# A change to a kernel

A Trainium2 kernel in raw Bass. Each change is traced through the code before it is run; then its result is given, and at the end why.

## The inputs

The reference program's inputs, by name, type and shape:

~~~text
L0_attn_x: float32 [16, 512, 128]
L0_attn_Wq: float32 [128, 128]
L0_attn_bq: float32 [128]
L0_attn_Wk: float32 [128, 128]
L0_attn_bk: float32 [128]
L0_attn_Wv: float32 [128, 128]
L0_attn_bv: float32 [128]
L0_attn_Wo: float32 [128, 128]
L0_attn_bo: float32 [128]
L0_ffn_g1: float32 [128]
L0_ffn_Wq: float32 [128, 128]
L0_ffn_Wdkv: float32 [128, 64]
L0_ffn_Wuk: float32 [64, 128]
L0_ffn_Wuv: float32 [64, 128]
L0_ffn_Wo: float32 [128, 128]
L0_ffn_g2: float32 [128]
L0_ffn_gate_w: float32 [128, 8]
L0_ffn_w1: float32 [8, 128, 256]
L0_ffn_w2: float32 [8, 256, 128]
L1_attn_Wq: float32 [128, 128]
L1_attn_bq: float32 [128]
L1_attn_Wk: float32 [128, 128]
L1_attn_bk: float32 [128]
L1_attn_Wv: float32 [128, 128]
L1_attn_bv: float32 [128]
L1_attn_Wo: float32 [128, 128]
L1_attn_bo: float32 [128]
L1_attn_rel_emb: float32 [511, 8]
L1_ffn_centroid: float32 [8, 128]
L1_ffn_Wg: float32 [8, 128, 342]
L1_ffn_bg: float32 [8, 342]
L1_ffn_W1: float32 [8, 128, 342]
L1_ffn_b1: float32 [8, 342]
L1_ffn_W2: float32 [8, 342, 128]
L1_ffn_b2: float32 [8, 128]
~~~

## The kernel

This version passes the check below. Parts that the changes do not touch are left out, as marked.

~~~python
from contextlib import ExitStack
import concourse.bass as bass
from concourse import mybir
F32 = mybir.dt.float32
BF16 = mybir.dt.bfloat16
ALU = mybir.AluOpType
ACT = mybir.ActivationFunctionType
AX = mybir.AxisListType
# ... lines 9 to 14 stand in the diff
    F0 = dram["L0_ffn_w1"].shape[2]
# ... lines 16 to 22 left out
    SCALE = float(DH) ** -0.5
# ... lines 24 to 35 stand in the diff
            return ctx.enter_context(nc.sbuf_tensor(name, shape, dt))
        def sem(name):
            return ctx.enter_context(nc.semaphore(name))
# ... lines 39 to 62 left out
        ident = sb("ident", [P, P])
# ... lines 64 to 69 left out
        sel_c = sb("sel_c", [P, 2, P], BF16)
        rev = sb("rev", [P, NT, E])
        power = sb("power", [P, 2, NT * E])
        rel_stack = sb("rel_stack", [P, 2 * T], BF16)
# ... lines 74 to 81 stand in the diff
        tmp = sb("tmp", [P, NT, D])
        xn_t = sb("xn_t", [P, T])
        h_t = sb("h_t", [P, T])
        c_t = sb("c_t", [LAT, T])
# ... lines 86 to 91 stand in the diff
        o_t["rel"] = o_t["mla"]
# ... lines 93 to 95 left out
        rstd = sb("rstd", [P, NT])
# ... lines 97 to 111 stand in the diff
        crow = sb("crow", [P, P], BF16)
        crow_mid = sb("crow_mid", [2, P])
        hid_a = probs[:, 0:3 * T].rearrange("p (n t) -> p n t", n=3)
        hid_b = probs[:, 3 * T:6 * T].rearrange("p (n t) -> p n t", n=3)
        hid_c = probs[:, 6 * T:9 * T].rearrange("p (n t) -> p n t", n=3)
# ... lines 117 to 123 stand in the diff
        s_load = sem("weights_loaded")
# ... lines 125 to 131 left out
        s_pow = sem("powers_done")
        s_gs = sem("power_inputs_ready")
# ... lines 134 to 138 left out
        s_proj = {a: sem("qk_projected_" + a) for a in ATT}
        s_vproj = {a: sem("v_projected_" + a) for a in ATT}
        s_lat = sem("latent_projected")
        s_ct = sem("c_t_copied")
        s_qkf = {a: sem("qk_copied_" + a) for a in ATT}
# ... lines 144 to 150 stand in the diff
        s_cp = {a: sem("max_split_" + a) for a in ("win", "mla")}
        s_sh = {a: sem("shift_rows_loaded_" + a) for a in ("win", "mla")}
        s_st = {a: sem("scores_t_" + a) for a in ("win", "mla")}
        s_ex = {a: sem("probs_ready_" + a) for a in ATT}
        s_pv = {a: sem("pv_done_" + a) for a in ATT}
        s_or = {a: sem("o_raw_copied_" + a) for a in ATT}
        s_ort = {a: sem("o_raw_transposed_" + a) for a in ATT}
        s_on = {a: sem("o_normalised_" + a) for a in ATT}
        s_ot = {a: sem("o_transposed_" + a) for a in ATT}
        s_otc = {a: sem("o_t_copied_" + a) for a in ATT}
# ... lines 161 to 171 left out
        s_wp = {0: sem("combine_split_0"), 1: sem("combine_split_1")}
# ... lines 173 to 181 left out
        s_dist = sem("squared_distance")
# ... lines 183 to 189 stand in the diff
        s_rc = sem("rel_max_over_keys")
        s_rct = sem("rel_max_row_transposed")
        s_rcs = sem("rel_max_split")
        s_rsh = sem("rel_scores_shifted")
        s_link2 = sem("rel_vector_chain")
# ... lines 195 to 211 left out
            loads.append((wd[:, e, :, :], dram["L1_ffn_W2"][e].rearrange("(c p) d -> p c d", p=CW)))
# ... lines 213 to 218 stand in the diff
            tail = NREL - 256
            relx = probs[0:DH, 0:1024]
            sp.dma_start(relx[:, 0:256], rel_t[:, tail:NREL]).then_inc(s_relx, 16)
            sp.dma_start(relx[:, 256:256 + NREL], rel_t).then_inc(s_relx, 16)
            with nc.allow_non_contiguous_dma(reason="one row repeated, and short biases"):
                for dst, src in bias_loads:
                    sp.dma_start(dst.rearrange("p e c -> p (e c)"), src).then_inc(s_load, 16)
                for dst, src in loads:
                    sp.dma_start(dst, src).then_inc(s_load, 16)
# ... lines 228 to 233 left out
            sp.wait_ge(s_rel_sp, 48)
            for n in range(2):
                for s, p in enumerate((0, 1, 2, 0, 1, 0)):
                    sp.dma_start(rel_stack[64 * n + DH * s:64 * n + DH * s + DH, n:2 * T],
                                 rel_d[p][:, 0:2 * T - n]).then_inc(s_rel_ld, 16)
            sp.wait_ge(s_load, NLOAD)
            sp.wait_ge(s_vset, 3)
            sp.wait_ge(s_out, 16)
            with sp.Fori(0, B) as i:
# ... lines 243 to 282 stand in the diff
        @block.gpsimd
        def _(pool):
            made = [0]
            def done(ins):
                made[0] += 1
                ins.then_inc(s_const, 1)
# ... lines 289 to 313 left out
            for n in range(2):
                keep(sel_c[:], ALU.not_equal, 1.0, -32 * n, [[-1, 2], [0, P]], 1)
                after()
# ... lines 317 to 328 stand in the diff
                return nc.scalar.activation(out, in_, ACT.Identity, bias=bias, scale=scale)
            act.wait_ge(s_load, NLOAD)
            act.wait_ge(s_vset, 3)
            with act.Fori(0, B) as i:
                def copy_qk(a, qbank, kbank, bq, bks):
                    if a != "win":
                        act.wait_ge(s_parts[{"mla": "win", "rel": "mla"}[a]], i * 2 + 2)
                    act.wait_ge(s_proj[a], i * 2 + 1)
                    ident_of(q_f[:], PS[:, qbank, :], bias=bq).then_inc(s_qkf[a], 1)
                    act.wait_ge(s_proj[a], i * 2 + 2)
                    ident_of(k_f[:], PS[:, kbank, :], bias=bks, scale=SCALE).then_inc(s_qkf[a], 1)
                act.wait_ge(s_tr, i * 3 + 1)
                ident_of(xn_t[:], PS[:, 0, :]).then_inc(s_xnt, 1)
                act.wait_ge(s_tr, i * 3 + 2)
                ident_of(h_t[:], PS[:, 1, :], scale=col["L0_ffn_g1"][:, 0:1]).then_inc(s_xnt, 1)
                act.wait_ge(s_lat, i + 1)
                ident_of(c_t[:], PS[0:LAT, 6, :]).then_inc(s_ct, 1)
                copy_qk("win", 2, 3, col["L0_attn_bq"][:, 0:1], bk0s[:, 0:1])
                copy_qk("mla", 5, 7, 0.0, 0.0)
                for n in range(H // 2):
                    if n >= 4 and n % 2 == 0:
                        act.wait_ge(s_pv["win"], i * 4 + n // 2 - 1)
                    act.wait_ge(s_st["win"], i * (H // 2) + n + 1)
# ... lines 352 to 354 left out
                    nc.scalar.activation(p2[:, :, 0:3 * WQ], PS[:, b:b + 2, 0:3 * WQ], ACT.Exp)
                    nc.scalar.activation(p2[:, :, 3 * WQ:3 * WQ + P],
                                         PS[:, b + 2, 0:2 * P].rearrange("p (r c) -> p r c", r=2),
                                         ACT.Exp).then_inc(s_ex["win"], 1)
                act.wait_ge(s_pv["win"], i * 4 + 4)
                for h in range(H):
                    if h >= 8 and h % 4 == 0:
                        act.wait_ge(s_pv["mla"], i * 4 + h // 4 - 1)
                    act.wait_ge(s_st["mla"], i * H + h + 1)
                    b = 3 * (h % 2)
                    o = (h // 4) % 2 * 5120 + (h % 4) * 1280
                    nc.scalar.activation(probs[:, o:o + 1280],
                                         PS[:, b:b + 3, :].rearrange("p b c -> p (b c)")[:, 0:1280],
                                         ACT.Exp).then_inc(s_ex["mla"], 1)
# ... lines 369 to 373 left out
                nc.scalar.activation(tc[:, 5], tc[:, 4], ACT.Exp).then_inc(s_ge[0], 1)
# ... lines 375 to 381 left out
                ident_of(y_t, PS[:, 6, :], bias=col["L0_attn_bo"][:, 0:1]).then_inc(s_yc[0], 1)
                act.wait_ge(s_tr, i * 3 + 3)
                ident_of(xn_t[:], PS[:, 0, :]).then_inc(s_xnt, 1)
                copy_qk("rel", 1, 2, col["L1_attn_bq"][:, 0:1], bk1s[:, 0:1])
# ... lines 386 to 399 stand in the diff
                    if n >= 3:
                        act.wait_ge(s_hu, i * N1 + n - 2)
                    nc.scalar.activation(hid_a[0:CW, n % 3], PS[0:CW, 2 * (n % 2), :], ACT.Silu,
# ... lines 403 to 409 stand in the diff
            cnt = [0]
            def link0(ins):
                cnt[0] += 1
                ins.then_inc(s_link0, 1)
# ... lines 414 to 417 left out
            v.memset(k_stack[0:96], 0.0)
            v.memset(k_stack[96:P], 1.0)
# ... lines 420 to 425 stand in the diff
            v.memset(vm[:, :, :, DH:DH + 1], 1.0)
# ... lines 427 to 446 left out
            with dve.Fori(0, B) as i:
                def link(ins):
                    cnt[0] += 1
                    ins.then_inc(s_link, 1)
                    dve.wait_ge(s_link, i * NLINK + cnt[0])
                def norm(src, dst, n, eps, rms, out_sem, out_value):
# ... lines 453 to 463 left out
                    else:
                        v.tensor_scalar_add(rvar[:], mv[:, :, 1], eps).then_inc(s_gs, 1)
                    dve.wait_ge(s_pow, i * 5 + n + 1)
                    for j in range(NT):
                        if rms:
                            last = v.tensor_scalar_mul(dst[:, j], src[:, j], rstd[:, j:j + 1])
                        else:
                            last = v.tensor_scalar(dst[:, j], src[:, j], mv[:, j, 0:1], rstd[:, j:j + 1],
                                                   ALU.subtract, ALU.mult)
                    last.then_inc(out_sem, 1)
# ... lines 474 to 484 stand in the diff
                    link(v.tensor_tensor(k_f[:], k_f[:], k_parts[:, 0], ALU.subtract))
                    v.tensor_copy(qd[1], q)
                    link(v.tensor_copy(k_parts[:, 1], k_f[:]))
                    v.tensor_tensor(qd[2], q, qd[1], ALU.subtract).then_inc(s_parts[a], 1)
                    v.tensor_tensor(k_parts[:, 2], k_f[:], k_parts[:, 1], ALU.subtract).then_inc(s_parts[a], 1)
                def copy_v(a, dst, bank, bias):
                    dve.wait_ge(s_vproj[a], i + 1)
                    out = dst[:, :, :, 0:DH]
                    src = PS[:, bank, :].rearrange("p (j h d) -> p j h d", j=NT, h=H)
                    if bias is None:
                        v.tensor_copy(out, src).then_inc(s_v[a], 1)
                    else:
                        for j in range(NT):
# ... lines 498 to 510 stand in the diff
                        v.tensor_copy(o_raw[:, g, :], PS[:, 6 + g % 2, :]).then_inc(s_or[a], 1)
                def normalise(a):
                    dve.wait_ge(s_ort[a], i + 1)
                    src = PS[:, 0:4, :].rearrange("p j (h c) -> p j h c", h=H)
# ... lines 515 to 545 left out
                def split_combine(k, bank):
                    dve.wait_ge(s_cbt[k], i + 1)
                    src = PS[0:E, bank, :]
# ... lines 549 to 554 left out
                    v.tensor_copy(wparts[64:64 + E], wt_f).then_inc(s_wp[k], 1)
# ... lines 556 to 559 left out
# ... lines 560 to 574 stand in the diff
                    b = 2 * (n % 3)
# ... lines 576 to 584 stand in the diff
                link(v.tensor_tensor(xn[:].rearrange("p j d -> p (j d)"), PS[:, 6, :],
# ... lines 586 to 617 left out
                v.tensor_scalar_max(top[:, 7], top[:, 7], 1e-12).then_inc(s_gs, 1)
# ... lines 619 to 659 stand in the diff
# ... lines 660 to 676 left out
        def _(pe):
            mm = nc.tensor.matmul
# ... lines 679 to 681 left out
            with pe.Fori(0, B) as i:
# ... lines 683 to 686 left out
                def by_token(bank, x_t, w, n):
# ... lines 688 to 696 stand in the diff
# ... lines 697 to 707 left out
                mm(PS[:, 3, :], W["L0_attn_Wk"][:], xn_t[:], start=True, stop=True).then_inc(s_proj["win"], 1)
                by_token(4, xn_t, W["L0_attn_Wv"][:], D).then_inc(s_vproj["win"], 1)
                pe.wait_ge(s_xnt, i * 3 + 2)
                mm(PS[:, 5, :], W["L0_ffn_Wq"][:], h_t[:], start=True, stop=True).then_inc(s_proj["mla"], 1)
                mm(PS[0:LAT, 6, :], wdkv[:], h_t[:], start=True, stop=True).then_inc(s_lat, 1)
                pe.wait_ge(s_ct, i + 1)
                mm(PS[:, 7, :], wuk[:], c_t[:], start=True, stop=True).then_inc(s_proj["mla"], 1)
                by_token(0, c_t, wuv[:], D).then_inc(s_vproj["mla"], 1)
# ... lines 716 to 740 stand in the diff
                        h = 2 * n + r
                        for kt in range(NT):
# ... lines 743 to 745 left out
                            mm(out, k_stack[:, h, kt * P:kt * P + P], q_stack[:, h, kt * P:kt * P + w],
                               start=first, stop=True, skip_group_check=True)
# ... lines 748 to 753 stand in the diff
                    p4 = probs[:, g % 2 * 5120:g % 2 * 5120 + 2560].rearrange("p (r c) -> p r c", r=4)
# ... lines 755 to 761 stand in the diff
                    last.then_inc(s_pv["win"], 1)
# ... lines 763 to 766 left out
# ... lines 767 to 773 stand in the diff
                    keys = P * (j + 1)
                    if n >= 3:
                        pe.wait_ge(s_mx["mla"], i * len(MLA_MAX) + n - 2)
                    for r in range(nh):
                        h = h0 + r
                        c = (r % per) * keys
                        mm(PS[:, b + r // per, c:c + keys], q_stack[:, h, j * P:j * P + P], k_stack[:, h, 0:keys],
                           start=(r % per == 0), stop=True, skip_group_check=True)
# ... lines 782 to 791 stand in the diff
                        w = T - kt * P
                        mm(PS[:, b + bank, c:c + w], k_stack[:, h, kt * P:kt * P + P], q_stack[:, h, kt * P:T],
                           start=first, stop=True, skip_group_check=True)
                        last = mm(PS[:, b + bank, c:c + P], identb[:], causal_kq[:], start=False, stop=True,
# ... lines 796 to 801 stand in the diff
                    p4 = probs[:, g % 2 * 5120:g % 2 * 5120 + 5120].rearrange("p (r c) -> p r c", r=4)
# ... lines 803 to 809 stand in the diff
                for h in range(H):
# ... lines 811 to 814 left out
                pe.wait_ge(s_or["mla"], i * 4 + 4)
# ... lines 816 to 859 left out
                mm(PS[:, 1, :], W["L1_attn_Wq"][:], xn_t[:], start=True, stop=True).then_inc(s_proj["rel"], 1)
                mm(PS[:, 2, :], W["L1_attn_Wk"][:], xn_t[:], start=True, stop=True).then_inc(s_proj["rel"], 1)
                by_token(3, xn_t, W["L1_attn_Wv"][:], D).then_inc(s_vproj["rel"], 1)
                by_token(4, xn_t, cen_t[:], E).then_inc(s_dist, 1)
                pe.wait_ge(s_cb[1], i + 1)
# ... lines 865 to 930 stand in the diff
# ... lines 931 to 936 left out
                pe.wait_ge(s_otc["rel"], i + 1)
# ... lines 938 to 978 left out
~~~

## The check

Each version is built for the chip and then run in the instruction-level simulator with its race detector on. The run must end, and the outputs must be finite and agree with the reference within bounds. A version can fail by a data race, a semaphore race, a deadlock, NaN or inf, wrong values, a read of memory that it has not written, or a refusal by the build. The simulator fills memory that was never written with NaN and refuses most reads of bytes that still belong to an earlier tile.

## Change 1, to the kernel above

~~~diff
--- before.py
+++ after.py
@@ -9,6 +9,8 @@
 def two_layers(nc, dram):
     B, T, D = dram["L0_attn_x"].shape
     H, DH = 16, 8
+    HT = H // 2
+    LB = 32
     P = 128
     NT = T // P
     E = dram["L0_ffn_gate_w"].shape[1]
@@ -24,12 +26,14 @@
     LOW = -1e30
     NREL = dram["L1_attn_rel_emb"].shape[0]
     QP = 3 * T + 1
+    VW = 16
     SHIFT = 112
-    HT = H // 2
-    LB = 32
     NCONST = 28
-    MLA_MAX = [(j, h0, n, n // 2) for j, n in ((0, 8), (1, 4), (2, 2), (3, 2)) for h0 in range(0, H, n)]
-    NS = 8
+    MLA_MAX = [(j, h0, n, n // 2) for half in (0, HT) for j, n in ((0, 8), (1, 4), (2, 2), (3, 2))
+               for h0 in range(half, half + HT, n)]
+    WIN_MAX = [(j, h0) for half in (0, HT) for j in range(NT) for h0 in range(half, half + HT, 4)]
+    NS = NT * (P // LB) * 2
+    NSQ = NS // NT
     ctx = ExitStack()
     with ctx:
         def sb(name, shape, dt=F32):
@@ -74,8 +78,8 @@
         q_stack = sb("q_stack", [P, H, T], BF16)
         k_stack = sb("k_stack", [P, H, T], BF16)
         probs = sb("probs", [P, 2 * 4 * 1280])
-        v0 = sb("v0", [P, NT, H, 32])
-        vm = sb("vm", [P, NT, H, 32])
+        v0 = sb("v0", [P, NT, H, VW])
+        vm = sb("vm", [P, NT, H, VW])
         x = sb("x", [P, NT, D])
         xn = sb("xn", [P, NT, D])
         x1 = sb("x1", [P, NT, D])
@@ -86,6 +90,7 @@
         q_f = sb("q_f", [P, T])
         k_f = sb("k_f", [P, T])
         q_parts = sb("q_parts", [P, 2 * QP], BF16)
+        q_plain = sb("q_plain", [P, 3, T], BF16)
         k_parts = sb("k_parts", [P, 3, T], BF16)
         o_raw = sb("o_raw", [P, 4, T])
         o_t = {"win": sb("o_t_win", [P, T]), "mla": sb("o_t_mla", [P, T])}
@@ -97,15 +102,13 @@
         rvar = sb("rvar", [P, NT])
         wt_full = sb("wt_full", [E, T])
         wt_mid = sb("wt_mid", [E, T], BF16)
-        negmax = sb("negmax", [P, 2 * H, NT])
-        cpart = sb("cpart", [NT * H, 2, P], BF16)
+        negmax = sb("negmax", [P, 2, 4 * HT, NT])
+        cpart = sb("cpart", [NT * HT, 2, 2, P], BF16)
         rden = sb("rden", [P, NT, H])
         top = sb("top", [P, 8, NT, E])
         tc = sb("tc", [P, 8, NT])
         wparts = sb("wparts", [P, T], BF16)
         wt_f = c_t[0:E, :]
-        q_win = sb("q_win", [P, H, P], BF16)
-        rel_win = sb("rel_win", [P, 640], BF16)
         mcol = sb("mcol", [P, 2, HT * LB])
         cm = sb("cm", [P, 2])
         pause = sb("pause", [P, 1])
@@ -117,7 +120,8 @@
         y_t = probs[:, 9 * T:10 * T]
         PS = ctx.enter_context(nc.psum_tensor("ps", [P, 8, 512], F32))
         scr = {(a, n): nc.dram_tensor(f"scr_{a}_{n}", [3 * DH, H, T], BF16, kind="Internal").ap()
-               for a in ("win", "mla", "rel") for n in ("qe", "qo", "k")}
+               for a, names in (("win", ("q", "k")), ("mla", ("q", "k")), ("rel", ("qe", "qo", "k")))
+               for n in names}
         zrow_d = nc.dram_tensor("zrow_d", [2, H * T], BF16, kind="Internal").ap()
         rel_d = nc.dram_tensor("rel_d", [3, DH, 1024], BF16, kind="Internal").ap()
         ATT = ("win", "mla", "rel")
@@ -144,7 +148,8 @@
         s_parts = {a: sem("parts_split_" + a) for a in ATT}
         s_v = {a: sem("v_copied_" + a) for a in ATT}
         s_scr = {a: sem("parts_stored_" + a) for a in ATT}
-        s_stk = {a: sem("stack_loaded_" + a) for a in ATT}
+        s_stk = {a: sem("q_stack_loaded_" + a) for a in ATT}
+        s_stkk = {a: sem("k_stack_loaded_" + a) for a in ATT}
         s_sc = {a: sem("scores_for_max_" + a) for a in ("win", "mla")}
         s_mx = {a: sem("max_taken_" + a) for a in ("win", "mla")}
         s_mxt = {a: sem("max_transposed_" + a) for a in ("win", "mla")}
@@ -183,7 +188,6 @@
         s_x1 = sem("x1_done")
         s_x2 = sem("x2_done")
         s_out = sem("zero_rows_and_out_stored")
-        s_qw = sem("rel_windows_copied")
         s_rs = sem("rel_scores")
         s_rm = sem("rel_max_over_key_tiles")
         s_rmt = sem("rel_max_transposed")
@@ -213,6 +217,9 @@
         bias_loads = [(bg[:], dram["L1_ffn_bg"]),
                       (bu[:], dram["L1_ffn_b1"])]
         NLOAD = 16 * (len(loads) + 2)
+        SCR = {"win": 16 * 6, "mla": 16 * 6, "rel": 16 * 9}
+        QST = {"win": 16 * 4, "mla": 16 * 4, "rel": 16 * 7}
+        KST = {"win": 16 * 4, "mla": 16 * 3, "rel": 16 * 6}
         @block.sync
         def _(sp):
             rel_t = dram["rel_emb_t"]
@@ -243,40 +250,43 @@
                 def store_parts(a):
                     sp.wait_ge(s_parts[a], i * 2 + 2)
                     for p in range(3):
-                        for n, src in (("qe", q_parts[:, p * T:p * T + T]),
-                                       ("qo", q_parts[:, 3 * T + p * T:3 * T + p * T + T]),
-                                       ("k", k_parts[:, p, :])):
+                        if a == "rel":
+                            parts = (("qe", q_parts[:, p * T:p * T + T]),
+                                     ("qo", q_parts[:, 3 * T + p * T:3 * T + p * T + T]))
+                        else:
+                            parts = (("q", q_plain[:, p, :]),)
+                        for n, src in parts + (("k", k_parts[:, p, :]),):
                             dst = scr[a, n][DH * p:DH * p + DH].rearrange("d h t -> h d t")
                             sp.dma_start(dst, src).then_inc(s_scr[a], 16)
-                def load_stack(a):
-                    sp.wait_ge(s_scr[a], i * 144 + 144)
+                def load_q_stack(a):
+                    sp.wait_ge(s_scr[a], i * SCR[a] + SCR[a])
                     sp.dma_start(q_stack[SHIFT:SHIFT + 2].rearrange("p h t -> p (h t)"), zrow_d)\
                       .then_inc(s_stk[a], 16)
-                    for n, name in enumerate(("qe", "qo")):
-                        for s, p in enumerate((0, 0, 0, 1, 1, 2)):
+                    for n, name in enumerate(("qe", "qo") if a == "rel" else ("q",)):
+                        for s, m, p in ((0, 3, 0), (3, 2, 1), (5, 1, 2)):
                             r = 64 * n + DH * s
-                            sp.dma_start(q_stack[r:r + DH], scr[a, name][DH * p:DH * p + DH])\
+                            src = scr[a, name][DH * p:DH * p + DH].rearrange("(o d) h t -> o d (h t)", o=1)
+                            sp.dma_start(q_stack[r:r + DH * m], src.to_broadcast([m, DH, H * T]))\
                               .then_inc(s_stk[a], 16)
-                        for s, m in ((0, 3), (3, 2), (5, 1)):
-                            r = 64 * n + DH * s
-                            sp.dma_start(k_stack[r:r + DH * m], scr[a, "k"][0:DH * m])\
-                              .then_inc(s_stk[a], 16)
-                def load_shift(a):
-                    sp.wait_ge(s_cp[a], i + 1)
+                def load_shift(a, half):
+                    sp.wait_ge(s_cp[a], i * 2 + half + 1)
                     for p in range(2):
-                        dst = q_stack[SHIFT + p:SHIFT + p + 1].rearrange("o h (j q) -> o (h j) q", j=NT)
-                        sp.dma_start(dst, cpart[:, p, :]).then_inc(s_sh[a], 16)
+                        dst = q_stack[SHIFT + p:SHIFT + p + 1, half * HT:half * HT + HT]\
+                            .rearrange("o h (j q) -> o (h j) q", j=NT)
+                        sp.dma_start(dst, cpart[:, half, p, :]).then_inc(s_sh[a], 16)
                 sp.dma_start(x[:], dram["L0_attn_x"][i].rearrange("(j p) d -> p j d", p=P)).then_inc(s_x, 16)
                 store_parts("win")
-                load_stack("win")
+                load_q_stack("win")
                 store_parts("mla")
-                load_shift("win")
+                load_shift("win", 0)
+                load_shift("win", 1)
                 sp.wait_ge(s_pv["win"], i * 4 + 4)
-                load_stack("mla")
-                load_shift("mla")
+                load_q_stack("mla")
+                load_shift("mla", 0)
+                load_shift("mla", 1)
                 store_parts("rel")
                 sp.wait_ge(s_pv["mla"], i * 4 + 4)
-                load_stack("rel")
+                load_q_stack("rel")
                 sp.wait_ge(s_x2, i + 1)
                 sp.dma_start(dram["out"][i].rearrange("(j p) d -> p j d", p=P), x1[:]).then_inc(s_out, 16)
             sp.wait_ge(s_out, 16 * B + 16)
@@ -317,12 +327,32 @@
             keep(band_qk[:], ALU.is_ge, LOW, WIN - 1 - WIN, [[1, WQ]], -1)
             keep(band_kq[:], ALU.is_ge, LOW, WIN - 1, [[-1, WQ]], 1)
             with pool.Fori(0, B) as i:
-                for n in range(4):
+                def power_of(n):
                     pool.wait_ge(s_gs, i * 5 + n + 1)
-                    nc.gpsimd.tensor_tensor(rstd[:], rvar[:], power[:, 1, 0:NT], ALU.pow).then_inc(s_pow, 1)
-                pool.wait_ge(s_gs, i * 5 + 5)
-                nc.gpsimd.tensor_tensor(top[:, 0], top[:, 7], power[:, 0, :].rearrange("p (j e) -> p j e", e=E),
-                                        ALU.pow).then_inc(s_pow, 1)
+                    if n == 4:
+                        nc.gpsimd.tensor_tensor(top[:, 0], top[:, 7],
+                                                power[:, 0, :].rearrange("p (j e) -> p j e", e=E),
+                                                ALU.pow).then_inc(s_pow, 1)
+                    else:
+                        nc.gpsimd.tensor_tensor(rstd[:], rvar[:], power[:, 1, 0:NT], ALU.pow).then_inc(s_pow, 1)
+                def load_k_stack(a):
+                    pool.wait_ge(s_scr[a], i * SCR[a] + SCR[a])
+                    if a == "win":
+                        pool.dma_start(k_stack[64:SHIFT].rearrange("p h t -> p (h t)"),
+                                       zrow_d[0:1].to_broadcast([SHIFT - 64, H * T])).then_inc(s_stkk[a], 16)
+                    for n in range(2 if a == "rel" else 1):
+                        for s, m in ((0, 3), (3, 2), (5, 1)):
+                            r = 64 * n + DH * s
+                            pool.dma_start(k_stack[r:r + DH * m], scr[a, "k"][0:DH * m]).then_inc(s_stkk[a], 16)
+                power_of(0)
+                power_of(1)
+                load_k_stack("win")
+                pool.wait_ge(s_pv["win"], i * 4 + 4)
+                load_k_stack("mla")
+                power_of(2)
+                power_of(3)
+                power_of(4)
+                load_k_stack("rel")
         @block.scalar
         def _(act):
             def ident_of(out, in_, bias=0.0, scale=1.0):
@@ -386,14 +416,16 @@
                 act.wait_ge(s_gd[1], i + 1)
                 nc.scalar.activation(tc[:, 5], tc[:, 4], ACT.Exp).then_inc(s_ge[1], 1)
                 pr = probs[:, 0:NT * H * P].rearrange("p (k h l) -> p k h l", k=NT, h=H)
-                with act.Fori(0, NT) as lq:
-                    for t in range(NS):
-                        act.wait_ge(s_rsh, i * 32 + lq * 8 + t + 1)
-                        lb, hh = t // 2, t % 2
-                        b = 2 * (t % 3)
-                        src = PS[:, b:b + 2, :].rearrange("p b (k h l) -> p (b k) h l", k=2, h=HT)
-                        nc.scalar.activation(pr[:, :, hh * HT:hh * HT + HT, lb * LB:lb * LB + LB], src,
-                                             ACT.Exp).then_inc(s_ex["rel"], 1)
+                for t in range(NS):
+                    q, hh = t // 2, t % 2
+                    if t >= NSQ and t % NSQ == 0:
+                        act.wait_ge(s_pv["rel"], i * 4 + t // NSQ)
+                    act.wait_ge(s_rsh, i * NS + t + 1)
+                    b = 2 * (t % 3)
+                    l = q % (P // LB) * LB
+                    nc.scalar.activation(pr[:, :, hh * HT:hh * HT + HT, l:l + LB],
+                                         PS[:, b:b + 2, :].rearrange("p b (k h l) -> p (b k) h l", k=2, h=HT),
+                                         ACT.Exp).then_inc(s_ex["rel"], 1)
                 N1 = E * C1
                 for n in range(N1):
                     act.wait_ge(s_up[1], i * N1 + n + 1)
@@ -403,7 +435,7 @@
                                          bias=bg[:, n // C1, n % C1:n % C1 + 1]).then_inc(s_si[1], 1)
                 act.wait_ge(s_yo[1], i + 1)
                 ident_of(y_t, PS[:, 6, :], bias=col["L1_attn_bo"][:, 0:1]).then_inc(s_yc[1], 1)
-        NLINK = 72
+        NLINK = 74
         @block.vector
         def _(dve):
             v = nc.vector
@@ -420,6 +452,7 @@
             v.memset(crow[:], 0.0)
             v.memset(q_parts[:], 0.0)
             v.memset(negmax[:], 0.0)
+            v.memset(PS[:, 6:8, :], 0.0)
             v.memset(v0[:], 0.0)
             link0(v.memset(vm[:], 0.0))
             v.memset(v0[:, :, :, DH:DH + 1], 1.0)
@@ -474,11 +507,16 @@
                     dve.wait_ge(out_sem, out_value)
                 def split_parts(a):
                     if a != "win":
-                        dve.wait_ge(s_scr[{"mla": "win", "rel": "mla"}[a]], i * 144 + 144)
+                        before = {"mla": "win", "rel": "mla"}[a]
+                        dve.wait_ge(s_scr[before], i * SCR[before] + SCR[before])
                     dve.wait_ge(s_qkf[a], i * 2 + 2)
-                    q = q_f[:].rearrange("p (u n) -> p n u", n=2)
-                    qp = q_parts[:].rearrange("p (n x) -> p n x", n=2)
-                    qd = [qp[:, :, p * T:p * T + T - 1:2] for p in range(3)]
+                    if a == "rel":
+                        q = q_f[:].rearrange("p (u n) -> p n u", n=2)
+                        qp = q_parts[:].rearrange("p (n x) -> p n x", n=2)
+                        qd = [qp[:, :, p * T:p * T + T - 1:2] for p in range(3)]
+                    else:
+                        q = q_f[:]
+                        qd = [q_plain[:, p] for p in range(3)]
                     v.tensor_copy(qd[0], q)
                     link(v.tensor_copy(k_parts[:, 0], k_f[:]))
                     v.tensor_tensor(q, q, qd[0], ALU.subtract)
@@ -498,13 +536,13 @@
                             last = v.tensor_tensor(out[:, j], src[:, j],
                                                    bias[:].rearrange("p (h d) -> p h d", h=H), ALU.add)
                         last.then_inc(s_v[a], 1)
-                def split_max(a):
-                    dve.wait_ge(s_mxt[a], i + 1)
+                def split_max(a, half):
+                    dve.wait_ge(s_mxt[a], i * 2 + half + 1)
                     if a == "mla":
-                        dve.wait_ge(s_sh["win"], i * 32 + 32)
-                    src = PS[0:NT * H, 6, 0:P]
-                    link(v.tensor_copy(cpart[:, 0], src))
-                    v.tensor_tensor(cpart[:, 1], src, cpart[:, 0], ALU.subtract).then_inc(s_cp[a], 1)
+                        dve.wait_ge(s_sh["win"], i * 64 + 64)
+                    src = PS[0:NT * HT, 6, half * P:half * P + P]
+                    link(v.tensor_copy(cpart[:, half, 0], src))
+                    v.tensor_tensor(cpart[:, half, 1], src, cpart[:, half, 0], ALU.subtract).then_inc(s_cp[a], 1)
                 def copy_o_raw(a):
                     for g in range(4):
                         dve.wait_ge(s_pv[a], i * 4 + g + 1)
@@ -560,15 +598,16 @@
                 copy_v("win", v0, 4, bv0)
                 split_parts("mla")
                 copy_v("mla", vm, 0, None)
-                for n in range(16):
-                    j, g = n // 4, n % 4
+                for n, (j, h0) in enumerate(WIN_MAX):
                     b = 2 * (n % 3)
                     lo = WIN if j == 0 else 0
                     dve.wait_ge(s_sc["win"], i * 16 + n + 1)
                     src = PS[:, b:b + 2, 0:2 * WQ].rearrange("p b (h c) -> p b h c", h=2)[:, :, :, lo:WQ]
-                    v.tensor_reduce(negmax[:, 4 * g:4 * g + 4, j], src, AX.X, ALU.max, negate=True)\
+                    v.tensor_reduce(negmax[:, h0 // HT, h0 % HT:h0 % HT + 4, j], src, AX.X, ALU.max, negate=True)\
                      .then_inc(s_mx["win"], 1)
-                split_max("win")
+                    if n == len(WIN_MAX) // 2 + 2:
+                        split_max("win", 0)
+                split_max("win", 1)
                 copy_o_raw("win")
                 normalise("win")
                 for n, (j, h0, nh, per) in enumerate(MLA_MAX):
@@ -576,9 +615,11 @@
                     keys = P * (j + 1)
                     dve.wait_ge(s_sc["mla"], i * len(MLA_MAX) + n + 1)
                     src = PS[:, b:b + 2, 0:per * keys].rearrange("p b (h c) -> p b h c", h=per)
-                    v.tensor_reduce(negmax[:, h0:h0 + nh, j], src, AX.X, ALU.max, negate=True)\
-                     .then_inc(s_mx["mla"], 1)
-                split_max("mla")
+                    v.tensor_reduce(negmax[:, h0 // HT, h0 % HT:h0 % HT + nh, j], src, AX.X, ALU.max,
+                                    negate=True).then_inc(s_mx["mla"], 1)
+                    if n == len(MLA_MAX) // 2 + 2:
+                        split_max("mla", 0)
+                split_max("mla", 1)
                 copy_o_raw("mla")
                 normalise("mla")
                 dve.wait_ge(s_mot, i + 1)
@@ -619,41 +660,42 @@
                 dve.wait_ge(s_pow, i * 5 + 5)
                 top_two(1)
                 split_combine(1, 5)
-                with dve.Fori(0, NT) as lq:
-                    dve.wait_ge(s_stk["rel"], i * 304 + 304)
-                    v.tensor_copy(q_win[:], q_stack[:, :, bass.ds(lq * P, P)])
-                    v.tensor_copy(rel_win[:], rel_stack[:, bass.ds(3 * P - lq * P, 640)]).then_inc(s_qw, 1)
-                    def max_tile(t):
-                        b = 2 * (t % 3)
-                        dve.wait_ge(s_rs, i * 32 + lq * 8 + t + 1)
-                        src = PS[:, b:b + 2, :].rearrange("p b (k c) -> p c (b k)", k=2)
-                        if t >= 2:
-                            dve.wait_ge(s_rmt, i * 32 + lq * 8 + t - 1)
-                        v.tensor_reduce(mcol[:, t % 2], src, AX.X, ALU.max).then_inc(s_rm, 1)
-                    def max_row(t):
-                        dve.wait_ge(s_rmt, i * 32 + lq * 8 + t + 1)
-                        v.tensor_reduce(cm[:], PS[:, 6, 0:2 * P].rearrange("p (c k) -> p c k", c=2), AX.X, ALU.max,
-                                        negate=True).then_inc(s_rc, 1)
-                        dve.wait_ge(s_rct, i * 32 + lq * 8 + t + 1)
-                        src = PS[0:2, 6, 2 * P:3 * P]
-                        if t >= 1:
-                            dve.wait_ge(s_rsh, i * 32 + lq * 8 + t)
-                        link2(v.tensor_copy(crow[0:2], src))
-                        link2(v.tensor_tensor(crow_mid[:], src, crow[0:2], ALU.subtract))
-                        v.tensor_copy(crow[32:34], crow_mid[:]).then_inc(s_rcs, 1)
-                    cnt2 = [0]
-                    def link2(ins):
-                        cnt2[0] += 1
-                        ins.then_inc(s_link2, 1)
-                        dve.wait_ge(s_link2, i * 64 + lq * 16 + cnt2[0])
-                    for t in range(NS + 1):
-                        if t >= 1:
-                            max_row(t - 1)
-                        if t < NS:
-                            max_tile(t)
-                    dve.wait_ge(s_pv["rel"], i * 4 + lq + 1)
-                    v.tensor_copy(o_raw[:, :, bass.ds(lq * P, P)],
+                base = i * NS
+                cnt2 = [0]
+                def link2(ins):
+                    cnt2[0] += 1
+                    ins.then_inc(s_link2, 1)
+                    dve.wait_ge(s_link2, i * 2 * NS + cnt2[0])
+                def max_tile(t):
+                    b = 2 * (t % 3)
+                    dve.wait_ge(s_rs, base + t + 1)
+                    src = PS[:, b:b + 2, :].rearrange("p b (k c) -> p c (b k)", k=2)
+                    if t >= 2:
+                        dve.wait_ge(s_rmt, base + t - 1)
+                    v.tensor_reduce(mcol[:, t % 2], src, AX.X, ALU.max).then_inc(s_rm, 1)
+                def max_row(t):
+                    dve.wait_ge(s_rmt, base + t + 1)
+                    v.tensor_reduce(cm[:], PS[:, 6, 0:2 * P].rearrange("p (c k) -> p c k", c=2), AX.X, ALU.max,
+                                    negate=True).then_inc(s_rc, 1)
+                    dve.wait_ge(s_rct, base + t + 1)
+                    src = PS[0:2, 6, 2 * P:3 * P]
+                    if t >= 1:
+                        dve.wait_ge(s_rsh, base + t)
+                    link2(v.tensor_copy(crow[0:2], src))
+                    link2(v.tensor_tensor(crow_mid[:], src, crow[0:2], ALU.subtract))
+                    v.tensor_copy(crow[32:34], crow_mid[:]).then_inc(s_rcs, 1)
+                def copy_quarter(q):
+                    dve.wait_ge(s_pv["rel"], i * 4 + q + 1)
+                    v.tensor_copy(o_raw[:, :, q * P:q * P + P],
                                   PS[:, 7, :].rearrange("p (g l) -> p g l", g=4)).then_inc(s_or["rel"], 1)
+                for t in range(NS + 1):
+                    if t >= 1:
+                        max_row(t - 1)
+                    if t < NS:
+                        max_tile(t)
+                    if t > NSQ and t % NSQ == 1 and t < NS:
+                        copy_quarter(t // NSQ - 1)
+                copy_quarter(NT - 1)
                 normalise("rel")
                 N1 = E * C1
                 for n in range(N1):
@@ -688,9 +730,10 @@
                     for j in range(NT):
                         last = mm(PS[:, bank, j * n:j * n + n], x_t[:, j * P:j * P + P], w, start=True, stop=True)
                     return last
-                def transpose_max(a, groups):
-                    pe.wait_ge(s_mx[a], i * groups + groups)
-                    nc.tensor.transpose(PS[:, 6, 0:P], negmax[:].rearrange("p h j -> p (h j)"), ident[:])\
+                def transpose_max(a, half, groups):
+                    pe.wait_ge(s_mx[a], i * groups + (half + 1) * groups // 2)
+                    nc.tensor.transpose(PS[:, 6, half * P:half * P + P],
+                                        negmax[:, half].rearrange("p h j -> p (h j)"), ident[:])\
                       .then_inc(s_mxt[a], 1)
                 def finish(a):
                     for j in range(NT):
@@ -716,25 +759,28 @@
                 pe.wait_ge(s_qkf["mla"], i * 2 + 2)
                 pe.wait_ge(s_v["win"], i + 1)
                 pe.wait_ge(s_v["mla"], i + 1)
-                pe.wait_ge(s_stk["win"], i * 304 + 304)
-                for n in range(16):
-                    j, g = n // 4, n % 4
+                pe.wait_ge(s_stk["win"], i * QST["win"] + QST["win"])
+                pe.wait_ge(s_stkk["win"], i * KST["win"] + KST["win"])
+                for n, (j, h0) in enumerate(WIN_MAX):
                     b = 2 * (n % 3)
                     lo = WIN if j == 0 else 0
                     if n >= 3:
                         pe.wait_ge(s_mx["win"], i * 16 + n - 2)
                     for r in range(4):
-                        h = 4 * g + r
+                        h = h0 + r
                         c = (r % 2) * WQ
                         out = PS[:, b + r // 2, c + lo:c + WQ]
                         mm(out, q_stack[:, h, j * P:j * P + P], k_stack[:, h, j * P - WIN + lo:j * P + P],
                            start=(r % 2 == 0), stop=True, skip_group_check=True)
                         last = mm(out, identb[:], band_qk[:, lo:WQ], start=False, stop=True, skip_group_check=True)
                     last.then_inc(s_sc["win"], 1)
-                transpose_max("win", 16)
-                pe.wait_ge(s_sh["win"], i * 32 + 32)
+                    if n == len(WIN_MAX) // 2 + 1:
+                        transpose_max("win", 0, len(WIN_MAX))
+                transpose_max("win", 1, len(WIN_MAX))
                 def win_scores(n):
                     b = 3 * (n % 2)
+                    if n % 4 == 0:
+                        pe.wait_ge(s_sh["win"], i * 64 + 32 * (n // 4) + 32)
                     if n >= 2:
                         pe.wait_ge(s_ex["win"], i * 8 + n - 1)
                     for r in range(2):
@@ -748,6 +794,8 @@
                             last = mm(out, identb[:], band_kq[:, 0:w], start=False, stop=True, skip_group_check=True)
                     last.then_inc(s_st["win"], 1)
                 def win_pv(g):
+                    if g == 0:
+                        pe.wait_ge(s_cp["win"], i * 2 + 2)
                     pe.wait_ge(s_ex["win"], i * 8 + 2 * g + 2)
                     if g >= 2:
                         pe.wait_ge(s_or["win"], i * 4 + g - 1)
@@ -755,7 +803,7 @@
                     for kt in range(NT):
                         w = WQ if kt < NT - 1 else P
                         for r in range(4):
-                            last = mm(PS[32 * r:32 * r + 32, 6 + g % 2, kt * P:kt * P + w],
+                            last = mm(PS[32 * r:32 * r + VW, 6 + g % 2, kt * P:kt * P + w],
                                       v0[:, kt, 4 * g + r, :], p4[:, r, kt * WQ:kt * WQ + w],
                                       start=(kt == 0), stop=True, skip_group_check=True,
                                       tile_position=(0, 32 * r))
@@ -767,7 +815,8 @@
                 win_pv(3)
                 pe.wait_ge(s_or["win"], i * 4 + 4)
                 finish("win")
-                pe.wait_ge(s_stk["mla"], i * 304 + 304)
+                pe.wait_ge(s_stk["mla"], i * QST["mla"] + QST["mla"])
+                pe.wait_ge(s_stkk["mla"], i * KST["mla"] + KST["mla"])
                 pe.wait_ge(s_otc["win"], i + 1)
                 for n, (j, h0, nh, per) in enumerate(MLA_MAX):
                     b = 2 * (n % 3)
@@ -782,10 +831,13 @@
                         last = mm(PS[:, b + r // per, c + keys - P:c + keys], identb[:], causal_qk[:],
                                   start=False, stop=True, skip_group_check=True)
                     last.then_inc(s_sc["mla"], 1)
-                transpose_max("mla", len(MLA_MAX))
-                pe.wait_ge(s_sh["mla"], i * 32 + 32)
+                    if n == len(MLA_MAX) // 2 + 1:
+                        transpose_max("mla", 0, len(MLA_MAX))
+                transpose_max("mla", 1, len(MLA_MAX))
                 def mla_scores(h):
                     b = 3 * (h % 2)
+                    if h % HT == 0:
+                        pe.wait_ge(s_sh["mla"], i * 64 + 32 * (h // HT) + 32)
                     if h >= 2:
                         pe.wait_ge(s_ex["mla"], i * H + h - 1)
                     for kt, (bank, c, first) in enumerate(((0, 0, True), (1, 0, True), (2, 0, True), (1, 384, False))):
@@ -796,6 +848,8 @@
                                   skip_group_check=True)
                     last.then_inc(s_st["mla"], 1)
                 def mla_pv(g):
+                    if g == 0:
+                        pe.wait_ge(s_cp["mla"], i * 2 + 2)
                     pe.wait_ge(s_ex["mla"], i * H + 4 * g + 4)
                     if g >= 2:
                         pe.wait_ge(s_or["mla"], i * 4 + g - 1)
@@ -803,7 +857,7 @@
                     for kt, c in enumerate((0, 512, 1024, 896)):
                         w = T - kt * P
                         for r in range(4):
-                            last = mm(PS[32 * r:32 * r + 32, 6 + g % 2, kt * P:T], vm[:, kt, 4 * g + r, :],
+                            last = mm(PS[32 * r:32 * r + VW, 6 + g % 2, kt * P:T], vm[:, kt, 4 * g + r, :],
                                       p4[:, r, c:c + w], start=(kt == 0), stop=True, skip_group_check=True,
                                       tile_position=(0, 32 * r))
                     last.then_inc(s_pv["mla"], 1)
@@ -865,66 +919,72 @@
                 for j in range(NT):
                     last = nc.tensor.transpose(PS[0:E, 5, j * P:j * P + P], top[:, 6, j, :], ident[:])
                 last.then_inc(s_cbt[1], 1)
-                with pe.Fori(0, NT) as lq:
-                    pe.wait_ge(s_wp[1], i + 1)
-                    pe.wait_ge(s_qkf["rel"], i * 2 + 2)
-                    pe.wait_ge(s_v["rel"], i + 1)
-                    pe.wait_ge(s_qw, i * 4 + lq + 1)
-                    base = i * 32 + lq * 8
-                    def scores(t, half):
-                        lb, hh = t // 2, t % 2
-                        bank = 2 * (t % 3) + half
-                        if half == 0 and t >= 3:
-                            pe.wait_ge(s_ex["rel"], base + t - 2)
-                        qs = q_win[:, hh * HT:hh * HT + HT, lb * LB:lb * LB + LB]
-                        out = PS[:, bank, :].rearrange("p (k h l) -> p k h l", k=2, h=HT)
-                        for k in range(2):
-                            kt = 2 * half + k
-                            for h in range(HT):
-                                mm(out[:, k, h, :], k_stack[:, hh * HT + h, kt * P:kt * P + P], qs[:, h, :],
-                                   start=(k == 0 and h == 0), stop=True, skip_group_check=True)
-                            for u in range(LB // 2):
-                                c = kt * P + P - 1 - (lb * LB + 2 * u)
-                                last = mm(out[:, k, :, 2 * u:2 * u + 2], rel_win[:, c:c + P], qs[:, :, 2 * u:2 * u + 2],
-                                          start=False, stop=True, skip_group_check=True)
-                        if half == 1:
-                            last.then_inc(s_rs, 1)
-                    def transpose_tile_max(t):
-                        pe.wait_ge(s_rm, base + t + 1)
+                pe.wait_ge(s_wp[1], i + 1)
+                pe.wait_ge(s_qkf["rel"], i * 2 + 2)
+                pe.wait_ge(s_v["rel"], i + 1)
+                pe.wait_ge(s_stk["rel"], i * QST["rel"] + QST["rel"])
+                pe.wait_ge(s_stkk["rel"], i * KST["rel"] + KST["rel"])
+                base = i * NS
+                def scores(t, kt):
+                    l0, hh = t // 2 * LB, t % 2
+                    if kt == 0 and t >= 3:
+                        pe.wait_ge(s_ex["rel"], base + t - 2)
+                    qs = q_stack[:, hh * HT:hh * HT + HT, l0:l0 + LB]
+                    out = PS[:, 2 * (t % 3) + kt // 2, kt % 2 * 2 * P:kt % 2 * 2 * P + 2 * P]\
+                        .rearrange("p (h l) -> p h l", h=HT)
+                    for h in range(HT):
+                        mm(out[:, h, :], k_stack[:, hh * HT + h, kt * P:kt * P + P], qs[:, h, :],
+                           start=(kt % 2 == 0 and h == 0), stop=True, skip_group_check=True)
+                    for u in range(LB // 2):
+                        c = kt * P + T - 1 - (l0 + 2 * u)
+                        last = mm(out[:, :, 2 * u:2 * u + 2], rel_stack[:, c:c + P], qs[:, :, 2 * u:2 * u + 2],
+                                  start=False, stop=True, skip_group_check=True)
+                    if kt == NT - 1:
+                        last.then_inc(s_rs, 1)
+                def transpose_tile_max(t):
+                    pe.wait_ge(s_rm, base + t + 1)
+                    for c in range(2):
+                        last = nc.tensor.transpose(PS[:, 6, c * P:c * P + P], mcol[:, t % 2, c * P:c * P + P],
+                                                   ident[:])
+                    last.then_inc(s_rmt, 1)
+                def transpose_row_max(t):
+                    pe.wait_ge(s_rc, base + t + 1)
+                    nc.tensor.transpose(PS[0:2, 6, 2 * P:3 * P], cm[:], ident[:]).then_inc(s_rct, 1)
+                def shift(t):
+                    pe.wait_ge(s_rcs, base + t + 1)
+                    for k in range(4):
                         for c in range(2):
-                            last = nc.tensor.transpose(PS[:, 6, c * P:c * P + P], mcol[:, t % 2, c * P:c * P + P],
-                                                       ident[:])
-                        last.then_inc(s_rmt, 1)
-                    def transpose_row_max(t):
-                        pe.wait_ge(s_rc, base + t + 1)
-                        nc.tensor.transpose(PS[0:2, 6, 2 * P:3 * P], cm[:], ident[:]).then_inc(s_rct, 1)
-                    def shift(t):
-                        pe.wait_ge(s_rcs, base + t + 1)
-                        for k in range(4):
-                            for c in range(2):
-                                last = mm(PS[:, 2 * (t % 3) + k // 2, (k % 2) * 2 * P + c * P:(k % 2) * 2 * P + c * P + P],
-                                          sel_c[:, c, :], crow[:], start=False, stop=True, skip_group_check=True)
-                        last.then_inc(s_rsh, 1)
-                    for t in range(NS + 2):
-                        if t < NS:
-                            scores(t, 0)
-                        if t >= 2:
-                            shift(t - 2)
-                        if 1 <= t <= NS:
-                            transpose_tile_max(t - 1)
-                        if t < NS:
-                            scores(t, 1)
-                        if 1 <= t <= NS:
-                            transpose_row_max(t - 1)
-                    pe.wait_ge(s_ex["rel"], base + NS)
+                            last = mm(PS[:, 2 * (t % 3) + k // 2, (k % 2) * 2 * P + c * P:(k % 2) * 2 * P + c * P + P],
+                                      sel_c[:, c, :], crow[:], start=False, stop=True, skip_group_check=True)
+                    last.then_inc(s_rsh, 1)
+                def sum_quarter(q):
+                    pe.wait_ge(s_ex["rel"], base + (q + 1) * NSQ)
+                    if q >= 1:
+                        pe.wait_ge(s_or["rel"], i * 4 + q)
                     pr = probs[:, 0:NT * H * P].rearrange("p (k h l) -> p k h l", k=NT, h=H)
                     for g in range(4):
                         for kt in range(NT):
                             for r in range(4):
-                                last = mm(PS[32 * r:32 * r + 32, 7, g * P:g * P + P], v0[:, kt, 4 * g + r, :],
+                                last = mm(PS[32 * r:32 * r + VW, 7, g * P:g * P + P], v0[:, kt, 4 * g + r, :],
                                           pr[:, kt, 4 * g + r, :], start=(g == 0 and kt == 0), stop=True,
                                           skip_group_check=True, tile_position=(0, 32 * r))
                     last.then_inc(s_pv["rel"], 1)
+                for t in range(NS + 2):
+                    if t < NS:
+                        scores(t, 0)
+                        scores(t, 1)
+                    if t >= 2:
+                        shift(t - 2)
+                    if t < NS:
+                        scores(t, 2)
+                    if 1 <= t <= NS:
+                        transpose_tile_max(t - 1)
+                    if t < NS:
+                        scores(t, 3)
+                    if 1 <= t <= NS:
+                        transpose_row_max(t - 1)
+                    if t > NSQ and t % NSQ == 1:
+                        sum_quarter(t // NSQ - 1)
                 pe.wait_ge(s_or["rel"], i * 4 + 4)
                 finish("rel")
                 def up1(n):
~~~

### Trace

1. Inventory in diff order.
- Constants: HT and LB move up. VW=16. MLA_MAX and WIN_MAX are ordered by head half. NS=4·4·2=32, NSQ=8.
- Buffers: v0 and vm shrink to 16 columns, `q_plain` is added, negmax is [P,2,32,4], cpart is [32,2,2,P], and q_win and rel_win go.
- DRAM scratch: win and mla use one "q" name. Semaphores: `s_stkk` comes, `s_qw` goes. SCR, QST and KST are added.
- SP: stores fewer parts, broadcasts q loads, and loads shift rows in two halves on `s_sh`.
- Pool: loads k_stack by DMA between the power operations.
- ACT: 32 unrolled rel tiles. DVE: PSUM memset of banks 6 and 7, two `split_max` halves, unrolled rel code, NLINK 74.
- PE: half transposes in bank 6, 16-row PV outputs, direct reads of q_stack and rel_stack, and `sum_quarter` on bank 7.

2. DMA totals. For win and mla, `store_parts` issues 3·2=6 copies, and for rel 3·3=9, matching SCR. `load_q_stack` issues 1+3=4, rel 1+6=7, matching QST. `load_k_stack` issues 1+3=4 for win, 3 for mla, 6 for rel, matching KST. Each of these waits asks for the entire running total, so no partial count can meet it.

3. Contents of the stacks. Does a stale q row 64..111 enter a win score after a rel pass? Win zeroes k_stack[64:112] from zrow_d, and mla keeps those zeros, so finite stale q contributes zero. Pool does not wait on s_out, but its `s_scr` wait depends on SP stores issued after `sp.wait_ge(s_out, 16)`. On trip 0, rows 64..111 of q_stack depend on an initial memset in lines left out. K slots (p0,p1,p2), (p0,p1), (p0) meet q slots (0,0,0), (1,1), (2) as before.

4. Reuse of the stacks. Pool waits for `s_pv["win"]` at 4i+4 before the mla k load. The rel k load waits on rel stores, whose inputs are produced after mla attention. The next win load waits for parts that DVE makes after rel's normalisation. The reads of k_stack are finished each time. q_plain for mla is rewritten only after `s_scr[before]` reaches i·96+96, and q_parts is separate.

5. Max halves on the compute engines. WIN_MAX has 16 groups. PE transposes half 0 after n=9, waiting for `s_mx` 8, and DVE splits after n=10. PE's half 1 transpose waits for mx 16, which follows reductions 11 to 15, themselves behind split 0 on DVE's FIFO queue. Bank 6 is therefore not written during that read. MLA_MAX has 11 groups per half, and (half+1)·22//2 gives 11 and 22; the transpose follows n=12 and the split n=13. Nothing waits in a circle. The transpose gives row 4h+j for h<8, hence 32 rows, matching `NT * HT`. Two more links give NLINK 74.

6. Shift rows in q_stack. Half 0 writes heads 0..7 while PE may still compute maxima for heads 8..15. These bytes are disjoint, and PE finished with heads 0..7 before the transpose. `win_pv(0)` waits for `s_cp` 2i+2 before overwriting bank 6, which closes that conflict.

7. Does the count in `s_sh` identify half 0? SP does:
`sp.wait_ge(s_cp[a], i * 2 + half + 1)`
then two `dma_start(...).then_inc(s_sh[a], 16)`.
For i=0, half 0 adds 32 in total and half 1 another 32. PE at n=0 does `pe.wait_ge(s_sh["win"], i * 64 + 32 * (n // 4) + 32)`, that is 32.
What permits half 1's DMAs? `s_cp`=2, from split 1, which needs `s_mxt`=2. That transpose is already before win_scores(0) on PE. Half 1 does not need PE to pass its wait at 32. SP also never waits for half 0's `s_sh` before issuing half 1.

8. Concrete schedule for step 7. Half 0's second DMA has reached, say, 14 of 16, so the semaphore stands at 30. Half 1 issues and two of its increments land. The value is 32, PE passes, and reads q_stack row 113 for heads 0..7 while two pieces are outstanding. The Trainium skill's page DMA: Bandwidth & Descriptors says two in-flight DMAs sharing a semaphore can satisfy an earlier DMA's threshold this way, and that issue on one queue does not give FIFO completion. The gap of reductions 11 to 15 makes it less likely in time but creates no edge. The mla wait at h=0 has the same form: `i * 64 + 32 * (h // HT) + 32`. The second wait, 64, is a full total and is sound.

9. 16-column PV. Could DVE read rows 16..31 of each quadrant unwritten? `v.memset(PS[:, 6:8, :], 0.0)` initializes all 128 partitions, and later contents are finite. Output partitions start at 32r, with tile position (0,32r). Normalisation uses the first 9 columns of each 32, which fit in 16. The first matmul of each row group has start=True, and the quadrants are independent.

10. Rel loop. For t=0, kt=3, u=0: c=384+511=895, ending at 1023 within 1024. It equals the old 3P offset plus old c. Starts occur at kt=0 and kt=2, once per bank. PE's edge to the rel_stack load is not in the printed lines; the wait for `s_rel_ld` is in lines left out.
At t=9 PE issues shift(7), then the row transpose for 8, then sum_quarter(0), which waits for ex 8. ACT tile 7 supplies that. ACT tile 8 waits for pv 1, so probs is not overwritten. DVE copies quarter 0 after max_tile(9). At t=17 and 25 PE waits for `s_or` 1 and 2. At t=33 shift(31) precedes sum_quarter(3), and DVE's final copy supplies the end. Links total 64 per trip, matching `2 * NS`. This loop has no cycle.

11. Space and operands. v0 and vm lose 4096 bytes each, q_win and rel_win lose 5376, and q_plain, negmax and cpart add 3072+512+512, so space shrinks. Pool's new operations are DMAs of matching dtype, not PSUM accesses. The broadcast q source has m·8 rows of 8192 elements, equal to its destination.

12. Weighing. Counts, bank ownership and the rel pipeline close on printed lines. The half-0 waits on `s_sh` do not: increments from either half can reach 32 above the trip base. It is met first at win_scores(0) on trip 0, and its detection does not require bad timing if the detector checks ordering. Doubt remains if the simulator credits one issuing queue with FIFO completion. The forecast is a semaphore race at that wait.

Verdict before the run: it fails with a semaphore race (chance of passing: 36 in 100).

### Result

The version failed with a semaphore race.

~~~text
SemaphoreRace: SP (I-168) increments semaphore 149:shift_rows_loaded_win from 32 to 48 and is not ordered after PE (I-2583)'s wait for it >= 32, which can be met by SP (I-165) (incremented it to 16), SP (I-166) (incremented it to 32) and also by SP (I-166) (incremented it to 32) and this update: on hardware the wait may pass after either.
~~~

## Trying a fix

Steps 7 and 8 found this fault: I-165 and I-166 are half 0's two copies, I-168 is half 1's first, and I-2583 is the wait for 32 in `win_scores(0)`. One wait inside `load_shift` covers both win and mla.

~~~diff
--- before.py
+++ after.py
@@ -271,4 +271,5 @@
                 def load_shift(a, half):
                     sp.wait_ge(s_cp[a], i * 2 + half + 1)
+                    sp.wait_ge(s_sh[a], i * 64 + 32 * half)
                     for p in range(2):
                         dst = q_stack[SHIFT + p:SHIFT + p + 1, half * HT:half * HT + HT]\
~~~

Half 1's DMAs now issue only after `s_sh` holds all 32 of half 0, so PE's wait at 32 can be met by those increments alone. At half 0 the threshold `i * 64` is the total of earlier trips. SP waits only for copies it has already issued, so no circle forms, and no count or buffer changes. The remaining risk is a second fault that the first one hid, in the rel loop, the 16-row outputs or the left-out lines. Chance of passing: 85 in 100.

The patched version passed the check.

The run confirms that the race on `s_sh` is gone and that no second fault showed; the patched version was not run on a chip. The patch cures the fault in win and in mla, though no run tested its mla part alone. It gives up the overlap of the two halves' shift-row copies: half 1's are issued only once half 0's have landed.

## Why change 1 failed

The rule comes from the message and the Trainium skill's page DMA: Bandwidth & Descriptors: in-flight copies that share a semaphore can fill an earlier threshold, and one queue gives no completion order. Before the change win and mla each made two shift-row copies a trip, and readers waited for their full total, `i * 32 + 32`, so a partial total could not pass.

A chip could read a stale shift row for heads 0 to 7. The five reductions in between probably make this rare but do not order it (not run).

The trace in hindsight. The forecast of a semaphore race at that wait was right, and steps 7 and 8 decided it. The example in step 8 (30 plus two) is the same kind of fault as the message's pairing, but it leaves half 0's second copy short, where the message's pairing leaves out the first.

The doubt in step 12, whether the simulator credits one issuing queue with FIFO completion, is settled: it does not. The weakness that step 8 named in the mla wait is absent from the patched version too, because `load_shift` serves both attentions.

Step 3 left the first-trip contents of q_stack rows 64..111 to omitted lines, and step 10 did the same for the edge to the rel_stack load. The patched version passed with both unchanged.

To carry over. When two batches of DMAs share a semaphore, check every wait for the first batch alone. It identifies that batch if the second batch's increments are ordered after the wait, or after all of the first batch's increments, as in the patch. If they are ordered after neither, increments of the second batch can stand in for missing ones of the first.
